# A change to a kernel

A Trainium2 kernel in raw Bass. Each change is traced through the code before it is run; then its result is given, and at the end why.

## The inputs

From the reference program:

~~~python
kernel_name = 'mk_seq_preln_d1_jaxref_r8_3473b1'
~~~

The reference program's inputs, by name, type and shape:

~~~text
L0_attn_tokens: float32 [16, 256, 128]
L0_attn_Wqg: float32 [128, 1280]
L0_attn_Wkv: float32 [128, 1280]
L0_attn_Wout: float32 [1024, 128]
L0_ffn_gate_kernel: float32 [128, 16]
L0_ffn_gate_bias: float32 [16]
L0_ffn_w_gate: float32 [16, 128, 64]
L0_ffn_w_up: float32 [16, 128, 64]
L0_ffn_w_down: float32 [16, 64, 128]
L0_ffn_sw_gate: float32 [128, 128]
L0_ffn_sw_up: float32 [128, 128]
L0_ffn_sw_down: float32 [128, 128]
~~~

## The kernel

This version passes the check below. Parts that the changes do not touch are left out, as marked.

~~~python
import math
from contextlib import ExitStack
import concourse.bass as bass
from concourse import mybir
F32 = mybir.dt.float32
F32R = mybir.dt.float32r
I32 = mybir.dt.int32
ALU = mybir.AluOpType
ACT = mybir.ActivationFunctionType
AX = mybir.AxisListType
P = 128
EPS_LN = 1e-5
# ... lines 13 to 17 left out
def kernel_body(nc, tokens, Wqg, Wkv, Wout, gate_kernel, gate_bias,
                               w_gate, w_up, w_down, sw_gate, sw_up, sw_down, out):
    B, N, D = tokens.shape
    E, _, M = w_gate.shape
    T = N // P
    DV = 64
    H = Wout.shape[0] // DV
    DK = Wqg.shape[1] // H - DV
    NP = H // 2
    EC = E // 2
    FC = EC + 1
    NG = 4
    EG = E // NG
    TOP_K = 4
    HK = H * DK
    HV = H * DV
    SLOTS = NP
    assert D == P and T == 2 and DK == 16 and 2 * M == P and 2 * DV == P and H == E == 16 and FC == 9
    SKIP = ("-", "skip", 0)
    FILL = [
# ... lines 38 to 42 left out
        [("O", "y", 0), ("O", "y", 1), ("L", "qk", 0)],
        [("F", "gu", 6), ("L", "qk", 1), ("L", "v", 0), ("F", "gu", 7)],
# ... lines 45 to 50 stand in the diff
             ("O", "rB", 0), ("O", "rB", 1), ("F", "cT", 0), ("F", "gu", 8), ("O", "rB", 2), ("O", "rB", 3), ("F", "cB", 0),
             ("O", "y", 0), ("F", "cB", 1), ("O", "y", 1), ("F", "cB", 2), ("F", "cB", 3), ("O", "x2T", 0), SKIP],
# ... lines 53 to 59 left out
    def fill(s):
        return ENDS.get(s, FILL)
    def order(s):
# ... lines 63 to 69 stand in the diff
        return (j - 1) % FC if b == B - 1 else j
# ... lines 71 to 76 left out
    def stages(s):
        on = {k for k, d in OFFSET.items() if k != "N" and 0 <= s + d < B}
        return on | {"N"} if on & {"P", "O"} else on
    FIRST_STEP, LAST_STEP = -2, B + 2
    with ExitStack() as ctx:
        def sb(name, shape, dt=F32):
            return ctx.enter_context(nc.sbuf_tensor(name, shape, dt))
        def sem(name):
            return ctx.enter_context(nc.semaphore(name))
        wqk = [sb(f"wqk_{k}", [P, 2 * HK], F32R) for k in ("hi", "lo")]
        wv = [sb(f"wv_{k}", [P, HV], F32R) for k in ("hi", "lo")]
        wg = [sb(f"wg_{k}", [P, HV], F32R) for k in ("hi", "lo")]
        weg = [sb(f"weg_{k}", [P, FC * P], F32R) for k in ("hi", "lo")]
        weu = [sb(f"weu_{k}", [P, FC * P], F32R) for k in ("hi", "lo")]
# ... lines 91 to 96 left out
        pick = sb("pick", [P, 3 * H])
        head16 = sb("head16", [P, 32])
        sel = sb("sel", [P, NP, P], F32R)
        lower = sb("lower", [P, NG, NG])
# ... lines 101 to 108 stand in the diff
        xh, xl = ([sb(f"{name}{q}", [P, N], F32R) for q in range(2)] for name in ("xh", "xl"))
        qk_parts = sb("qk_parts", [P, 2, 2, 2, N], F32R)
        qk_sq = sb("qk_sq", [P, 2, 2, N])
        qkt = [sb(f"qkt{q}", [P, 2, NP, N], F32R) for q in range(2)]
        qk_rows = [nc.dram_tensor(f"qk_rows{q}", [2 * 2 * NP * 2 * DK, N], F32, kind="Internal").ap() for q in range(2)]
        v = [sb(f"v{m}", [P, T, HV]) for m in range(3)]
        r = [sb(f"r{k}", [P, 2 * N]) for k in range(2)]
        p = [sb(f"p{k}", [P, 2 * N]) for k in range(4)]
# ... lines 117 to 124 stand in the diff
        xn2 = sb("xn2", [P, T, D])
# ... lines 126 to 131 stand in the diff
        def activations(b):
            return it_last if b == B - 1 else it
        o_sb = sb("o_sb", [P, T, D])
        st1, mv1 = sb("st1", [P, T, 6]), sb("mv1", [P, T, 2])
        st2, mv2 = sb("st2", [P, T, 6]), sb("mv2", [P, T, 2])
        minus_half = sb("minus_half", [P, 1])
        var1, rstd1 = sb("var1", [P, T]), sb("rstd1", [P, T])
# ... lines 139 to 142 left out
        ssqk = sb("ssqk", [P, T, 2 * H])
        n2 = ss[:, NS:]
        rk2, vs = sb("rk2", [P, T, H]), sb("vs", [P, T, H])
        rq2 = [sb(f"rq2_{q}", [P, T, H]) for q in range(2)]
# ... lines 147 to 154 left out
        ps_s = [ctx.enter_context(nc.psum_tensor(f"ps_s{k}", [P, 512], F32)) for k in range(2)]
        ps_a = ctx.enter_context(nc.psum_tensor("ps_a", [P, 512], F32))
        ps_d = ctx.enter_context(nc.psum_tensor("ps_d", [P, 512], F32))
        ps_f = [ctx.enter_context(nc.psum_tensor(f"ps_f{k}", [P, 512], F32)) for k in range(4)]
# ... lines 159 to 171 left out
        eq, comb = scratch(240, [T, NG, NG]), scratch(272, [T, E])
        repl = scratch(304, [T, EB])
# ... lines 174 to 180 stand in the diff
        out_stored = sem("out_stored")
        consts_pool, consts_dve = sem("consts_pool"), sem("consts_dve")
        w_hi, w_lo = sem("w_hi"), sem("w_lo")
        done = {k: sem(f"{k}_done") for k in JOBS}
        read = {k: sem(f"{k}_read") for k in JOBS}
        scores_done, values_done = sem("scores_done"), sem("values_done")
        relu_done, probs_done = sem("relu_done"), sem("probs_done")
# ... lines 188 to 193 stand in the diff
        n_ready, tanh_n, r_ready = sem("n_ready"), sem("tanh_n"), sem("r_ready")
        ln2_ready, x2h_ready = sem("ln2_ready"), sem("x2h_ready")
        silu_done, c_ready = sem("silu_done"), sem("c_ready")
        c_stored, c_spread, it_scaled, ch_t = sem("c_stored"), sem("c_spread"), sem("it_scaled"), sem("ch_t")
        pool_gated = sem("pool_gated")
        ch_l, ch_p, ch_o, ch_n, ch_f = (sem(f"ch_{k}") for k in "lponf")
# ... lines 200 to 206 left out
        def wait(eng, semaphore, value):
            if not isinstance(value, int) or value > 0:
                eng.wait_ge(semaphore, value)
# ... lines 210 to 215 stand in the diff
        def _(sp):
            def load_x(b, q):
                sp.dma_start(x_in[q][:], tokens[b].rearrange("(t p) d -> p t d", p=P)).then_inc(x_loaded[q], 16)
            load_x(0, 0)
# ... lines 220 to 239 stand in the diff
            def load_qk(q):
                rows = qk_rows[q].rearrange("(l a k e d) n -> l a e d k n", l=2, a=2, e=2, d=DK)
                both = qk_rows[q].rearrange("(l m e d) n -> l e d m n", l=2, e=2, d=DK)
                for e in range(2):
                    for slot in range(4):
                        at = 64 * e + DK * slot
                        dst = qkt[q][at:at + DK, :, :, :].bitcast(F32)
                        lq, lk = slot // 2, slot % 2
                        if lq == lk:
                            sp.dma_start(dst.rearrange("p a k n -> p (a k) n"), both[lq, e]).then_inc(qk_loaded[q], 16)
                        else:
                            sp.dma_start(dst[:, 0], rows[lq, 0, e]).then_inc(qk_loaded[q], 16)
                            sp.dma_start(dst[:, 1], rows[lk, 1, e]).then_inc(qk_loaded[q], 16)
# ... lines 253 to 261 left out
            def step(s, q, on, at):
# ... lines 263 to 266 left out
                if "A" in on:
                    wait(sp, read["y"], 2 * (s - 1))
                    sp.dma_start(x_res[q][:], tokens[s].rearrange("(t p) d -> p t d", p=P)).then_inc(x_back[q], 16)
                if "F" in on and at < B:
                    spread_combine(s - 2)
                if "L" in on:
                    b = s + 2
# ... lines 274 to 284 stand in the diff
        @block.gpsimd
        def _(pool):
            n = [0]
            def built(ins):
                n[0] += 1
                ins.then_inc(consts_pool, 1)
                pool.wait_ge(consts_pool, n[0])
            built(pool.memset(minus_half[:], -0.5))
# ... lines 293 to 316 stand in the diff
                for j in range(FC):
                    if gated_by_pool(b, j):
                        part = activations(b)[:, chunk(b, j), :]
                        pool.wait_ge(read["gu"], FC * b + j + 1)
                        pool.tensor_tensor(part, part, cb[:, j % NP, :], ALU.mult).then_inc(pool_gated, 1)
            def scale_values(b, half, ts):
                pool.wait_ge(vs_ready, b + 1)
                pool.wait_ge(read["v"], 4 * b + 4)
                for t in ts:
                    view = v[b % 3][:, t, half * 512:(half + 1) * 512].rearrange("p (h d) -> p h d", d=DV)
                    scale = vs[:, t, half * NP:(half + 1) * NP]
                    pool.tensor_tensor(view, view, broadcast(scale, [P, NP, DV], 2), ALU.mult).then_inc(v_normed, 1)
            def step(s, q, on, at):
                if at in (B, B + 1):
                    gate_up_copies(s - 2)
# ... lines 332 to 346 stand in the diff
                    if k == 6 and "O" in on:
                        pool.wait_ge(ch_n, 3 * s)
                        root(rstd2, var2, rstd2_ready)
                    if "F" in on and at < B and k in (5, 6, 7):
                        b = s - 2
                        for j in ((0, 1), (2,), (3,))[k - 5]:
# ... lines 353 to 355 left out
                            pool.tensor_tensor(part, part, cb[:, 2 * j:2 * j + 2, :], ALU.mult).then_inc(it_scaled, 1)
            run_flat(step)
# ... lines 358 to 375 stand in the diff
                    for t in range(T):
                        last = pe.transpose(ps[:, tok[t]], xn[:, t, :], ident[:])
                elif kind == "qk":
                    if j == 0:
                        pe.wait_ge(xh_ready, b + 1)
                        pe.wait_ge(read["xT"], b + 1)
# ... lines 382 to 387 stand in the diff
                elif kind == "g":
# ... lines 389 to 391 left out
                elif kind == "ones":
                    sums = []
# ... lines 394 to 471 left out
            def wait_for_bank(n, s, at):
                m, d = n - 4, 0
                while True:
# ... lines 475 to 477 left out
                    stage, kind, j = order(at + d)[m]
                    if stage in stages(at + d):
                        break
                    if at + d < FIRST_STEP:
                        return
# ... lines 483 to 490 stand in the diff
                            wait(pe, relu_done, 16 * b + 2 * k + e - 1)
                        rows = slice(64 * e, 64 * e + 64)
# ... lines 493 to 495 left out
                        if t == T - 1:
# ... lines 497 to 503 stand in the diff
                    for stage, kind, j in fill(at)[k]:
                        if kind == "y2" and at == B + 2:
# ... lines 506 to 508 left out
                        elif stage in on:
# ... lines 510 to 519 stand in the diff
                        if k in (0, 4):
# ... lines 521 to 532 left out
        def _(act):
            act.wait_ge(consts_pool, 1)
            act.activation(carrier2[:], minus_half[0:1, 0:1], ACT.Silu)
# ... lines 536 to 577 stand in the diff
                    act.wait_ge(done[kind], count)
                    act.activation(v[b % 3][:, j // 2, (j % 2) * 512:(j % 2 + 1) * 512], ps[:], ACT.Copy)
                    wait(act, sums_done, 4 * b + j - 1)
                    act.activation(squares_at(j), ps[:], ACT.Square).then_inc(read[kind], 1)
# ... lines 582 to 607 left out
                elif kind == "gu":
# ... lines 609 to 611 left out
                    act.activation(activations(b)[:, chunk(b, j), :], ps[:, 0:N], ACT.Silu).then_inc(silu_done, 1)
                    if gated_by_pool(b, j):
                        wait(act, pool_gated, gated_so_far(b, j) - NP)
                        act.activation(cb[:, j % NP, :], ps[:, N:2 * N], ACT.Copy).then_inc(read[kind], 1)
# ... lines 616 to 646 stand in the diff
            class Chain:
                def __init__(self, semaphore, per, b):
                    self.semaphore, self.per, self.b, self.n = semaphore, per, b, 0
                def __call__(self, ins, apart=False):
                    self.n += 1
                    assert self.n <= self.per
                    ins.then_inc(self.semaphore, 1)
                    dve.wait_ge(self.semaphore, self.b * self.per + self.n)
                    if apart:
                        dve.memset(carrier[:], 0.0)
                def end(self):
                    assert self.n == self.per, self.n
# ... lines 659 to 662 left out
            def newton(link):
                m, y, t = ss[:], roots, half_m[:]
                link(dve.tensor_tensor(t, m, y, ALU.mult))
                link(dve.scalar_tensor_tensor(out=t, in0=t, scalar=-0.5, in1=y, op0=ALU.mult, op1=ALU.mult))
                link(dve.scalar_tensor_tensor(out=y, in0=t, scalar=1.5, in1=y, op0=ALU.add, op1=ALU.mult))
            NORM_OPS, P_OPS, O_OPS, F_OPS = 11, 2, 4, 17
            def row_stats(link, x, st, mv, var):
                for t in range(T):
                    last = dve.bn_stats(st[:, t, :], x[:, t, :])
                link(last, apart=True)
                for t in range(T):
                    last = dve.bn_aggr(mv[:, t, :], st[:, t, :])
                link(last)
                link(dve.tensor_scalar(var[:], mv[:, :, 1], EPS_LN, None, ALU.add))
            copies = [0]
            def normed_rows(which, x, mv, rstd, dst, ready):
                seen = rstd_seen[which]
                copies[0] += 1
                dve.tensor_copy(seen, rstd[:]).then_inc(rstd_copied, 1)
                dve.wait_ge(rstd_copied, copies[0])
                for t in range(T):
                    last = dve.scalar_tensor_tensor(out=dst[:, t, :], in0=x[:, t, :], scalar=mv[:, t, 0:1],
                                                    in1=seen[:, t:t + 1].broadcast_to([P, D]),
                                                    op0=ALU.subtract, op1=ALU.mult)
                last.then_inc(ready, 1)
            n = [0]
            def built(ins):
                n[0] += 1
                ins.then_inc(consts_dve, 1)
                dve.wait_ge(consts_dve, n[0])
# ... lines 693 to 702 left out
                last = dve.memset(lower[:, g, 0:g], 1.0)
# ... lines 704 to 733 stand in the diff
                dve.wait_ge(read["v"], 4 * b + j + 1)
                dve.tensor_reduce(ssv[:, t, half * NP:(half + 1) * NP],
                                  squares_at(j).rearrange("p (h d) -> p h d", d=DV), AX.X, ALU.add)\
                   .then_inc(sums_done, 1)
            def head_sums(P_on, O_on, s):
                dve.wait_ge(done["nT"], s + 2)
                sums = bank[("nT", 0)][:, 0:T * 3 * H].rearrange("p (t h) -> p t h", t=T)
                if O_on:
                    last = dve.tensor_copy(n2.rearrange("p (t h) -> p t h", t=T), sums[:, :, 0:H])
                if P_on:
                    last = dve.tensor_scalar(ssqk[:], sums[:, :, H:3 * H], MIN_NORM2, None, ALU.max)
                last.then_inc(read["nT"], 1)
            def norms_start(link, P_on, O_on, s):
                if P_on:
                    dve.wait_ge(sums_done, 4 * s + 8)
                dve.wait_ge(read["nT"], s + 2)
                seed(link)
            def head_norms(link, b, c):
                c = c[:].rearrange("p t h -> p (t h)")
                link(dve.tensor_tensor(n_too, n2, rn2, ALU.mult))
# ... lines 754 to 763 stand in the diff
                dve.wait_ge(tanh_n, b + 1)
# ... lines 765 to 767 left out
            def split(link, dst, src, ready):
                hi = dst[:, :, 0, :]
# ... lines 770 to 825 left out
            def step(s, q, on, at):
# ... lines 827 to 837 left out
                        dve.tensor_tensor(part, bank[("gu", c)][:, N:2 * N], part, ALU.mult).then_inc(read["gu"], 1)
# ... lines 839 to 843 left out
                        dve.tensor_tensor(part, bank[("rB", j)][:].rearrange("p (c n) -> p c n", n=N), part, ALU.mult)\
# ... lines 845 to 860 left out
                        dve.tensor_tensor(o_sb[:, t, :], bank[("y2", t)][:, 0:D], x1[pq][:, t, :], ALU.add)\
# ... lines 862 to 871 left out
                def gated_heads(k):
                    if ("A" in on and k > 0) or (O and k == 0):
                        pair, ab = (k - 1, s) if k > 0 else (NP - 1, b)
                        dve.wait_ge(a2_done, 8 * ab + pair + 1)
                        dve.wait_ge(gate_ready, 4 * ab + pair // 2 + 1)
                        part = heads3[ab % 3][:, pair, :]
                        dve.tensor_tensor(part, ps_a[:, 0:N], part, ALU.mult).then_inc(aw_done, 1)
# ... lines 879 to 895 left out
                    dve.tensor_tensor(x2l[:], bank[("x2T", 0)][:, 0:N], x2h[:].bitcast(F32), ALU.subtract)\
# ... lines 897 to 926 left out
                def last_experts():
# ... lines 928 to 936 left out
                    gate_up([7])
# ... lines 938 to 943 stand in the diff
                    return last_experts()
                for k in range(SLOTS):
# ... lines 946 to 980 left out
                    if k == 3:
# ... lines 982 to 987 left out
                        if L_on:
# ... lines 989 to 996 stand in the diff
                        if O:
# ... lines 998 to 1000 left out
                        gated_heads(k)
# ... lines 1002 to 1017 stand in the diff
                            residual_row(1)
# ... lines 1019 to 1024 stand in the diff
                        gated_heads(k)
                        if F:
# ... lines 1027 to 1034 stand in the diff
                            second_norm()
                        if F:
# ... lines 1037 to 1063 left out
~~~

## The check

Each version is built for the chip and then run in the instruction-level simulator with its race detector on. The run must end, and the outputs must be finite and agree with the reference within bounds. A version can fail by a data race, a semaphore race, a deadlock, NaN or inf, wrong values, a read of memory that it has not written, or a refusal by the build. The simulator fills memory that was never written with NaN and refuses most reads of bytes that still belong to an earlier tile.

## Change 1, to the kernel above

~~~diff
--- before.py
+++ after.py
@@ -45,6 +45,26 @@
         [("L", "v", 1), ("F", "gu", 8), ("O", "x2T", 0), ("L", "v", 2), SKIP, SKIP],
     ]
     ENDS = {
+        -2: [
+            [("L", "xT", 0)], [("L", "qk", 0), ("L", "qk", 1), ("L", "v", 0)], [("L", "qs", 0), ("L", "ks", 0)],
+            [("L", "v", 1), SKIP], [], [], [], [],
+        ],
+        -1: [
+            [("N", "ones", 0), ("P", "v", 2)], [("P", "v", 3), ("N", "nT", 0)], [("P", "qs", 1), ("P", "ks", 1)],
+            [("L", "xT", 0), ("P", "g", 0)], [], [], [], [],
+        ],
+        0: [
+            [("A", "qs", 2), ("A", "ks", 2), ("A", "g", 1)], [("A", "qs", 3), ("A", "ks", 3), ("P", "qk", 0)],
+            [("P", "qk", 1), ("P", "v", 0), ("A", "g", 2)], [("P", "v", 1), ("P", "v", 2), ("A", "g", 3)],
+            [("P", "v", 3), ("N", "ones", 0), ("L", "xT", 0)], [("N", "nT", 0), ("L", "qk", 0), ("L", "qk", 1)],
+            [("P", "g", 0), ("L", "v", 0), ("P", "g", 1)], [("L", "v", 1), ("L", "v", 2), SKIP],
+        ],
+        1: [
+            [("A", "g", 2), ("P", "v", 3), ("N", "ones", 0)], [("N", "nT", 0), ("A", "g", 3)], [("F", "gu", 0), ("P", "g", 0), ("P", "g", 1)],
+            [("P", "g", 2), ("O", "rT", 0)], [("O", "rB", 0), ("O", "rB", 1), ("O", "rB", 2), ("L", "xT", 0), ("O", "rB", 3)],
+            [("P", "g", 3), ("O", "y", 0), ("O", "y", 1), ("L", "qk", 0)], [("L", "qk", 1), ("L", "v", 0)],
+            [("L", "v", 1), ("O", "x2T", 0), ("L", "v", 2)],
+        ],
         B: [
             [("F", "lg", 0), ("N", "ones", 0), ("D", "y2", 0), ("N", "nT", 0), ("D", "y2", 1), ("F", "gu", 0), ("F", "gu", 1),
              ("F", "gu", 2), ("F", "gu", 3), ("F", "gu", 4), ("F", "gu", 5), ("O", "rT", 0), ("F", "gu", 6), ("F", "gu", 7),
@@ -63,7 +83,7 @@
         return [job for slot in fill(s) for job in slot]
     assert all(len(plan) == SLOTS and sum(len(slot) for slot in plan) % 4 == 0 for plan in (FILL, *ENDS.values()))
     OFFSET = {"L": 2, "P": 1, "N": 1, "A": 0, "O": -1, "F": -2, "D": -3}
-    JOBS = {"xT": 1, "qk": 2, "v": 4, "g": 4, "ones": 1, "nT": 1, "rT": 1, "rB": 4, "y": 2,
+    JOBS = {"xT": 1, "qk": 2, "qs": NP // 2, "ks": NP // 2, "v": 4, "g": 4, "ones": 1, "nT": 1, "rT": 1, "rB": 4, "y": 2,
             "x2T": 1, "lg": 1, "gu": FC, "cD": 1, "cT": 1, "cB": 4, "y2": 2}
     BY_DMA = B - 2
     def chunk(b, j):
@@ -101,8 +121,7 @@
         big = sb("big", [P, 4 * NP * N])
         a2 = big[:, 0:NP * N].rearrange("p (c n) -> p c n", n=N)
         heads3 = [big[:, m * NP * N:(m + 1) * NP * N].rearrange("p (c n) -> p c n", n=N) for m in (1, 2, 3)]
-        raw_experts = 4 * NP * N - 2 * FC * P
-        assert 2 * (HK + HV) <= 2 * NP * N <= raw_experts
+        assert 2 * (HK + HV) <= 2 * NP * N
         x_in = [sb(f"x_in{q}", [P, T, D]) for q in range(2)]
         x_res = [sb(f"x_res{q}", [P, T, D]) for q in range(2)]
         xn = sb("xn", [P, T, D])
@@ -117,8 +136,9 @@
         rs = sb("rs", [P, T, 2, H])
         rt, ct = sb("rt", [P, N], F32R), sb("ct", [P, N], F32R)
         sq = sb("sq", [P, 2 * 512])
-        selraw = sq[:, 0:NP * P].rearrange("p (c n) -> p c n", n=P)
+        selraw = big[:, 3 * NP * N:3 * NP * N + NP * P].rearrange("p (c n) -> p c n", n=P)
         comb_rows, ctr, cb = sb("comb_rows", [P, T, E]), sb("ctr", [E, N]), sb("cb", [P, NP, N])
+        qk_spread = qkt[1][:, 0].rearrange("p (a l c) n -> p a l (c n)", a=2, l=2)
         c_rows = nc.dram_tensor("c_rows", [2, NP * N], F32, kind="Internal").ap()
         x1 = [sb(f"x1_{q}", [P, T, D]) for q in range(2)]
         n2row = sb("n2row", [P, N])
@@ -126,6 +146,8 @@
         x2t = xn2[:].rearrange("p t d -> p (t d)")
         x2h, x2l = sb("x2h", [P, N], F32R), sb("x2l", [P, N], F32R)
         it = sb("it", [P, FC, N])
+        raw_experts = it[:].rearrange("p c n -> p (c n)")
+        assert FC * N == 2 * FC * P
         cs = sb("cs", [P, T, 2, E])
         it_last = big[:, 2 * NP * N:2 * NP * N + FC * N].rearrange("p (c n) -> p c n", n=N)
         assert (B - 1) % 3 == 0
@@ -174,7 +196,8 @@
         bank = {}
         def place_banks(s):
             bank.clear()
-            bank.update({job[1:]: ps_f[n % 4] for n, job in enumerate(order(s)) if job != SKIP})
+            for n, job in enumerate(order(s)):
+                bank[job] = bank[job[1:]] = ps_f[n % 4]
         x_loaded, x_back = ([sem(f"{name}{q}") for q in range(2)] for name in ("x_loaded", "x_back"))
         w_loaded = [sem(f"w_loaded{k}") for k in range(4)]
         c_loaded = sem("c_loaded")
@@ -188,6 +211,7 @@
         a2_done, aw_done = sem("a2_done"), sem("aw_done")
         ln1_ready, xh_ready, rstd1_ready, rstd2_ready = sem("ln1_ready"), sem("xh_ready"), sem("rstd1_ready"), sem("rstd2_ready")
         qk_squared = sem("qk_squared")
+        wg_low, high_copied = sem("wg_low"), sem("high_copied")
         qk_stored, qk_loaded = [sem(f"qk_stored{q}") for q in range(2)], [sem(f"qk_loaded{q}") for q in range(2)]
         sums_done, vs_ready, v_normed = sem("sums_done"), sem("vs_ready"), sem("v_normed")
         gate_ready = sem("gate_ready")
@@ -210,6 +234,10 @@
         def broadcast(ap, shape, at):
             return ap.unsqueeze(at).broadcast_to(shape)
         QK_LOADS = 12 * 16
+        def moved_by_dma(b):
+            return (b + 1) // 2
+        def low_parts_alone(b):
+            return b in (1, 2)
         def squares_at(j):
             return sq[:, (j % 2) * 512:(j % 2 + 1) * 512]
         @block.sync
@@ -220,20 +248,20 @@
             sp.dma_start(big[:, 0:HK + HV], Wqg).then_inc(w_loaded[0], 16)
             sp.dma_start(big[:, HK + HV:2 * (HK + HV)], Wkv).then_inc(w_loaded[3], 16)
             load_x(1, 1)
-            base = raw_experts
-            for w, sw in ((w_gate, sw_gate), (w_up, sw_up)):
-                k = 1 if w is w_gate else 2
-                sp.dma_start(big[:, base:base + E * M].rearrange("p (e m) -> p e m", m=M),
-                             w.rearrange("e h m -> h e m")).then_inc(w_loaded[k], 16)
-                sp.dma_start(big[:, base + E * M:base + FC * P], sw).then_inc(w_loaded[k], 16)
-                base += FC * P
             sp.dma_start(wout[:], Wout.rearrange("(c p) n -> p c n", p=P)).then_inc(c_loaded, 16)
             sp.dma_start(wdown[:, 0:EC, :], w_down.rearrange("(c e) m h -> (e m) c h", e=2)).then_inc(c_loaded, 16)
             sp.dma_start(wdown[:, EC, :], sw_down).then_inc(c_loaded, 16)
             sp.dma_start(wroute[:], gate_kernel).then_inc(c_loaded, 16)
             sp.dma_start(bias[:], gate_bias.rearrange("(a e) -> a e", a=1).broadcast_to([P, E])).then_inc(c_loaded, 16)
+            def load_experts():
+                base = 0
+                for k, w, sw in ((1, w_gate, sw_gate), (2, w_up, sw_up)):
+                    sp.dma_start(raw_experts[:, base:base + E * M].rearrange("p (e m) -> p e m", m=M),
+                                 w.rearrange("e h m -> h e m")).then_inc(w_loaded[k], 16)
+                    sp.dma_start(raw_experts[:, base + E * M:base + FC * P], sw).then_inc(w_loaded[k], 16)
+                    base += FC * P
             def store_qk(b, q):
-                wait(sp, qk_loaded[q], (b - q) * (QK_LOADS // 2))
+                wait(sp, qk_loaded[q], moved_by_dma(b - 2) * QK_LOADS)
                 rows = qk_rows[q].rearrange("(l p) n -> p l n", p=P)
                 sp.dma_start(rows, qk_parts[:].rearrange("p l a c n -> p (l a c) n").bitcast(F32))\
                   .then_inc(qk_stored[q], 16)
@@ -274,11 +302,14 @@
                     if b + 2 < B:
                         sp.wait_ge(ln1_ready, b + 1)
                         load_x(b + 2, q)
-                    sp.wait_ge(read["qk"], 2 * b + 2)
-                    store_qk(b, q)
-                    sp.wait_ge(qk_stored[q], (b - q) * 8 + 16)
-                    wait(sp, scores_done, 16 * (b - 1))
-                    load_qk(q)
+                    if b > 0:
+                        sp.wait_ge(read["qk"], 2 * b + 2)
+                        store_qk(b, q)
+                        sp.wait_ge(qk_stored[q], moved_by_dma(b) * 16)
+                        wait(sp, scores_done, 16 * (b - 1))
+                        load_qk(q)
+                    if b == 1:
+                        load_experts()
             for s in range(FIRST_STEP, LAST_STEP + 1):
                 step(s, s % 2, stages(s), s)
             sp.wait_ge(out_stored, 16 * B)
@@ -293,24 +324,40 @@
             built(pool.memset(ident[:], 0.0))
             built(pool.affine_select(out=ident[:], in_=ident[:], compare_op=ALU.not_equal, fill=1.0, base=0,
                                      pattern=[[-1, P]], channel_multiplier=1))
-            def tables():
+            built(pool.memset(pick[:], 0.0))
+            view = pick[:, 0:H].rearrange("p (a j e) -> p a j e", j=4, e=2)
+            built(pool.affine_select(out=view, in_=view, compare_op=ALU.not_equal, fill=1.0, base=0,
+                                     pattern=[[-2, 2], [-32, 4], [-1, 2]], channel_multiplier=1))
+            view = pick[:, H:3 * H].rearrange("p (c j) -> p c j", j=8)
+            built(pool.affine_select(out=view, in_=view, compare_op=ALU.not_equal, fill=1.0, base=-8,
+                                     pattern=[[-32, 4], [-1, 8]], channel_multiplier=1))
+            built(pool.memset(head16[:], 1.0))
+            built(pool.affine_select(out=head16[:], in_=head16[:], compare_op=ALU.is_ge, fill=0.0, base=8 * DK,
+                                     pattern=[[-DK, 32]], channel_multiplier=1))
+            built(pool.affine_select(out=head16[:], in_=head16[:], compare_op=ALU.is_ge, fill=0.0, base=DK - 1 - 8 * DK,
+                                     pattern=[[DK, 32]], channel_multiplier=-1))
+            built(pool.memset(qkt[1][:, 0].bitcast(F32), 0.0))
+            for a in range(2):
+                for l in range(2):
+                    view = qk_spread[:, a, l].rearrange("p (m k d) -> p m k d", k=4, d=DK)
+                    view = view[:, :, 2 * l:2 * l + 2] if a == 0 else view[:, :, l::2]
+                    built(pool.affine_select(out=view, in_=view.bitcast(F32), compare_op=ALU.not_equal, fill=1.0, base=0,
+                                             pattern=[[-DK, 2 * NG], [0, 2], [-1, DK]], channel_multiplier=1))
+            def select_table():
                 built(pool.memset(selraw, 0.0))
                 for part in range(2):
                     view = selraw.rearrange("k c (e m) -> k c e m", e=2)
                     built(pool.affine_select(out=view, in_=view, compare_op=ALU.not_equal, fill=1.0, base=-H * part,
                                              pattern=[[-2, NP], [-1, 2], [0, DV]], channel_multiplier=1))
-                built(pool.memset(pick[:], 0.0))
-                view = pick[:, 0:H].rearrange("p (a j e) -> p a j e", j=4, e=2)
-                built(pool.affine_select(out=view, in_=view, compare_op=ALU.not_equal, fill=1.0, base=0,
-                                         pattern=[[-2, 2], [-32, 4], [-1, 2]], channel_multiplier=1))
-                view = pick[:, H:3 * H].rearrange("p (c j) -> p c j", j=8)
-                built(pool.affine_select(out=view, in_=view, compare_op=ALU.not_equal, fill=1.0, base=-8,
-                                         pattern=[[-32, 4], [-1, 8]], channel_multiplier=1))
-                built(pool.memset(head16[:], 1.0))
-                built(pool.affine_select(out=head16[:], in_=head16[:], compare_op=ALU.is_ge, fill=0.0, base=8 * DK,
-                                         pattern=[[-DK, 32]], channel_multiplier=1))
-                built(pool.affine_select(out=head16[:], in_=head16[:], compare_op=ALU.is_ge, fill=0.0, base=DK - 1 - 8 * DK,
-                                         pattern=[[DK, 32]], channel_multiplier=-1))
+            def low_gate_weights():
+                pool.wait_ge(w_hi, 4)
+                hi, lo = (w[:].rearrange("p (h c) -> p h c", c=DV) for w in wg)
+                pool.tensor_tensor(lo, big[:, 0:HK + HV].rearrange("p (h c) -> p h c", h=H)[:, :, DK:], hi.bitcast(F32),
+                                   ALU.subtract).then_inc(wg_low, 1)
+            def square(s, h):
+                wait(pool, values_done, 8 * s + (h - 4) // 2 + 1)
+                pool.wait_ge(relu_done, 16 * s + h + 1)
+                pool.tensor_tensor(p[h % 4][:], r[h % 2][:], r[h % 2][:], ALU.mult).then_inc(probs_done, 1)
             def root(dst, src, ready):
                 pool.tensor_tensor(dst[:], src[:], minus_half[:].broadcast_to([P, T]), ALU.pow).then_inc(ready, 1)
             def gate_up_copies(b):
@@ -332,15 +379,17 @@
                 for k in range(SLOTS):
                     if "A" in on:
                         for h in (2 * k, 2 * k + 1):
-                            wait(pool, values_done, 8 * s + (h - 4) // 2 + 1)
-                            pool.wait_ge(relu_done, 16 * s + h + 1)
-                            pool.tensor_tensor(p[h % 4][:], r[h % 2][:], r[h % 2][:], ALU.mult).then_inc(probs_done, 1)
-                    if k == 1 and "L" in on:
+                            if (at, k) != (0, 0):
+                                square(s, h)
+                    if k == (0 if at < 0 else 1) and "L" in on:
                         pool.wait_ge(ch_l, 3 * (s + 3))
                         root(rstd1, var1, rstd1_ready)
-                    if k == 1 and at == FIRST_STEP:
-                        tables()
-                    if "P" in on and k == 4:
+                    if (at, k) == (-1, 1):
+                        select_table()
+                        square(0, 0)
+                        square(0, 1)
+                        low_gate_weights()
+                    if "P" in on and k == (7 if at == 0 else 4):
                         scale_values(s + 1, 0, (0, 1))
                     if "A" in on and k in (0, 1):
                         scale_values(s, 1, (k,))
@@ -358,18 +407,20 @@
         @block.tensor
         def _(pe):
             pe.wait_ge(consts_pool, 3)
-            weights = {"qk": 2, "v": 3, "g": 4, "gu": 6, "lg": 7, "y": 7, "y2": 7}
+            weights = {"qk": 2, "v": 3, "lg": 4, "y": 4, "y2": 4, "gu": 6}
             def three(dst, stat, mov):
                 pe.matmul(dst, stat[0], mov[0], start=True, stop=False)
                 pe.matmul(dst, stat[0], mov[1], start=False, stop=False)
                 return pe.matmul(dst, stat[1], mov[0], start=False, stop=True)
             def filler(stage, kind, j, s, q, on, at):
                 b = s + OFFSET[stage]
-                ps = bank[(kind, j)]
+                ps = bank[(stage, kind, j)]
                 pb = 1 - q
-                xb = q if stage == "L" else pb
+                xb = b % 2
                 if at < 3 and kind in weights:
-                    pe.wait_ge(w_lo, weights[kind])
+                    pe.wait_ge(w_lo, j + 1 if kind == "qk" else weights[kind])
+                if at < 3 and kind == "g":
+                    pe.wait_ge(wg_low, 1)
                 tok = [slice(t * P, (t + 1) * P) for t in range(T)]
                 if kind == "xT":
                     pe.wait_ge(ln1_ready, b + 1)
@@ -382,6 +433,16 @@
                     for c in range(2):
                         cols = slice(j * HK + c * P, j * HK + (c + 1) * P)
                         last = three(ps[:, c * N:(c + 1) * N], (wqk[0][:, cols], wqk[1][:, cols]), (xh[xb][:], xl[xb][:]))
+                elif kind in ("qs", "ks"):
+                    a, m = 0 if kind == "qs" else 1, 2 * j
+                    if j == 0:
+                        pe.wait_ge(consts_pool, 14)
+                        pe.wait_ge(read["qk"], 2)
+                    for c in range(2):
+                        rows = slice((m + c) % NG * P, ((m + c) % NG + 1) * P)
+                        for l in range(2):
+                            last = pe.matmul(ps[:, c * N:(c + 1) * N], qk_spread[:, a, l, rows],
+                                             qk_parts[:, l, a, (m + c) // NG, :], start=(l == 0), stop=(l == 1))
                 elif kind == "v":
                     half = slice((j % 2) * 512, (j % 2 + 1) * 512)
                     last = three(ps[:, :], (xh[xb][:, tok[j // 2]], xl[xb][:, tok[j // 2]]), (wv[0][:, half], wv[1][:, half]))
@@ -483,8 +544,11 @@
                     m -= 4
                 wait(pe, read[kind], nth(kind, s + d + OFFSET[stage]) * JOBS[kind] + j + 1)
             def scores(b, q, k):
-                if k == 0:
-                    pe.wait_ge(qk_loaded[q], (b - q) * (QK_LOADS // 2) + QK_LOADS)
+                if b == 0 and k % 2 == 0:
+                    pe.wait_ge(read["qs"], k // 2 + 1)
+                    pe.wait_ge(read["ks"], k // 2 + 1)
+                elif k == 0:
+                    pe.wait_ge(qk_loaded[q], moved_by_dma(b) * QK_LOADS)
                 for t in range(T):
                     for e in range(2):
                         if t == 0:
@@ -497,7 +561,8 @@
                             last.then_inc(scores_done, 1)
             def step(s, q, on, at):
                 if at == FIRST_STEP + 1:
-                    pe.wait_ge(consts_pool, 12)
+                    pe.wait_ge(consts_pool, 9)
+                if at == 1:
                     pe.wait_ge(consts_dve, 3)
                 n = 0
                 for k in range(SLOTS):
@@ -510,10 +575,12 @@
                             wait_for_bank(n, s, at)
                             filler(stage, kind, j, s, q, on, at)
                         n += 1
+                    if (at, k) == (FIRST_STEP, 2):
+                        scores(0, 0, 0)
                     if k < SLOTS - 1:
                         if "A" in on:
                             scores(s, q, k + 1)
-                    elif "A" in stages(at + 1):
+                    elif "A" in stages(at + 1) and at >= 0:
                         scores(s + 1, 1 - q, 0)
                     if "A" in on:
                         wait(pe, aw_done, 8 * s + k)
@@ -536,42 +603,51 @@
             act.wait_ge(w_loaded[0], 16)
             gq = big[:, 0:HK + HV].rearrange("p (h c) -> p h c", h=H)
             kv = big[:, HK + HV:2 * (HK + HV)].rearrange("p (h c) -> p h c", h=H)
-            base = raw_experts
             def heads(w, c):
                 return w.rearrange("p (h c) -> p h c", c=c)
             act.activation(heads(wqk[0][:, 0:HK], DK), gq[:, :, 0:DK], ACT.Copy).then_inc(w_hi, 1)
-            act.wait_ge(w_loaded[3], 16)
-            act.activation(heads(wqk[0][:, HK:2 * HK], DK), kv[:, :, 0:DK], ACT.Copy).then_inc(w_hi, 1)
-            def value_weights():
+            def key_value_weights():
+                act.wait_ge(w_loaded[3], 16)
+                act.activation(heads(wqk[0][:, HK:2 * HK], DK), kv[:, :, 0:DK], ACT.Copy).then_inc(w_hi, 1)
                 act.activation(heads(wv[0][:], DV), kv[:, :, DK:], ACT.Copy).then_inc(w_hi, 1)
+            def gate_weights():
                 act.activation(heads(wg[0][:], DV), gq[:, :, DK:], ACT.Copy).then_inc(w_hi, 1)
-                act.wait_ge(consts_dve, 3)
             def expert_weights():
                 act.wait_ge(w_loaded[1], 32)
-                act.activation(weg[0][:], big[:, base:base + FC * P], ACT.Copy).then_inc(w_hi, 1)
+                act.activation(weg[0][:], raw_experts[:, 0:FC * P], ACT.Copy).then_inc(w_hi, 1)
                 act.wait_ge(w_loaded[2], 32)
-                act.activation(weu[0][:], big[:, base + FC * P:base + 2 * FC * P], ACT.Copy).then_inc(w_hi, 1)
-            def gates(j, s, q):
-                b = s + 1
+                act.activation(weu[0][:], raw_experts[:, FC * P:2 * FC * P], ACT.Copy).then_inc(w_hi, 1)
+            def rectify(s, k):
+                for h in (2 * k, 2 * k + 1):
+                    wait(act, probs_done, 16 * s + h - 1)
+                    act.wait_ge(scores_done, 16 * s + h + 1)
+                    act.activation(r[h % 2][:], ps_s[h % 2][:], ACT.Relu).then_inc(relu_done, 1)
+            def gates(stage, j, s):
+                b = s + OFFSET[stage]
                 dst = heads3[b % 3][:, 2 * j:2 * j + 2, :]
                 act.wait_ge(read["g"], 4 * b + j + 1)
                 act.activation(dst, dst, ACT.Tanh).then_inc(gate_ready, 1)
             def evacuate(stage, kind, j, s, q):
                 b = s + OFFSET[stage]
                 pq = 1 - q
-                ps = bank[(kind, j)]
+                ps = bank[(stage, kind, j)]
                 count = nth(kind, b) * JOBS[kind] + j + 1
                 if kind == "xT":
                     wait(act, done["g"], 4 * (b - 1))
                     act.wait_ge(done[kind], count)
-                    act.activation(xh[q][:], ps[:, 0:N], ACT.Copy).then_inc(xh_ready, 1)
+                    act.activation(xh[b % 2][:], ps[:, 0:N], ACT.Copy).then_inc(xh_ready, 1)
                 elif kind == "qk":
-                    wait(act, qk_stored[pq], (b - pq) * 8 + 8)
+                    whole = ps[:].rearrange("p (c n) -> p c n", n=N)
+                    if not low_parts_alone(b):
+                        wait(act, qk_stored[1 - b % 2], moved_by_dma(b - 1) * 16)
+                        act.wait_ge(done[kind], count)
+                        act.activation(qk_parts[:, 0, j, :, :], whole, ACT.Copy)
                     act.wait_ge(done[kind], count)
-                    whole = ps[:].rearrange("p (c n) -> p c n", n=N)
-                    act.activation(qk_parts[:, 0, j, :, :], whole, ACT.Copy)
                     wait(act, done["ones"], b)
                     act.activation(qk_sq[:, j, :, :], whole, ACT.Square).then_inc(qk_squared, 1)
+                elif kind == "qs":
+                    act.wait_ge(done[kind], count)
+                    act.activation(qkt[0][:, 0, 2 * j:2 * j + 2, :], ps[:].rearrange("p (c n) -> p c n", n=N), ACT.Copy)                       .then_inc(read[kind], 1)
                 elif kind == "v":
                     if j == 0:
                         wait(act, values_done, 8 * (b - 2))
@@ -616,31 +692,36 @@
             def step(s, q, on, at):
                 for k in range(SLOTS):
                     if "A" in on:
-                        for h in (2 * k, 2 * k + 1):
-                            wait(act, probs_done, 16 * s + h - 1)
-                            act.wait_ge(scores_done, 16 * s + h + 1)
-                            act.activation(r[h % 2][:], ps_s[h % 2][:], ACT.Relu).then_inc(relu_done, 1)
+                        if (at, k) != (0, 0):
+                            rectify(s, k)
                     if ("A" in on and k > 0) or ("O" in on and k == 0):
                         pair, b = (k - 1, s) if k > 0 else (NP - 1, s - 1)
                         if pair == 0:
-                            wait(act, done["ones"], s + 2)
                             if at == 0:
-                                act.wait_ge(w_lo, 4)
+                                act.wait_ge(w_lo, 3)
+                                act.wait_ge(wg_low, 1)
+                            else:
+                                wait(act, done["ones"], s + 2)
                         act.wait_ge(values_done, 8 * b + pair + 1)
                         act.activation(a2[:, pair, :], ps_a[:, 0:N], ACT.Square).then_inc(a2_done, 1)
-                    if at == -1 and k == 4:
+                    if at == 1 and k == 4:
                         expert_weights()
                     for stage, kind, j in fill(at)[k]:
                         if stage in on:
                             evacuate(stage, kind, j, s, q)
-                        if (kind, j) == ("qk", 1) and at == FIRST_STEP:
-                            value_weights()
+                            if kind == "g" and stage == "A":
+                                gates(stage, j, s)
+                        if (kind, j) == ("xT", 0) and at == FIRST_STEP:
+                            key_value_weights()
+                        if (kind, j) == ("v", 3) and at == FIRST_STEP + 1:
+                            rectify(0, 0)
+                            gate_weights()
                         if (kind, j) == ("gu", 2 if at == B else 0) and "O" in on:
                             act.wait_ge(n_ready, s)
                             act.activation(nn[:], nn[:], ACT.Tanh).then_inc(tanh_n, 1)
                     for stage, kind, j in fill(at)[k - 1] if k > 0 else ():
-                        if kind == "g" and stage in on:
-                            gates(j, s, q)
+                        if kind == "g" and stage in on and stage == "P":
+                            gates(stage, j, s)
             run_flat(step)
         @block.vector
         def _(dve):
@@ -704,30 +785,39 @@
             built(last)
             gq = big[:, 0:HK + HV].rearrange("p (h c) -> p h c", h=H)
             kv = big[:, HK + HV:2 * (HK + HV)].rearrange("p (h c) -> p h c", h=H)
-            base = raw_experts
             def rest(k, w, raw, c):
                 dve.wait_ge(w_hi, k)
                 lo, hi = w[1], w[0]
                 if c:
                     lo, hi = lo.rearrange("p (h c) -> p h c", c=c), hi.rearrange("p (h c) -> p h c", c=c)
                 dve.tensor_tensor(lo, raw, hi.bitcast(F32), ALU.subtract).then_inc(w_lo, 1)
-            def query_key_weights():
-                rest(1, [w[:, 0:HK] for w in wqk], gq[:, :, 0:DK], DK)
-                rest(2, [w[:, HK:2 * HK] for w in wqk], kv[:, :, 0:DK], DK)
-            def value_weights():
-                rest(3, [w[:] for w in wv], kv[:, :, DK:], DV)
-                rest(4, [w[:] for w in wg], gq[:, :, DK:], DV)
-                dve.wait_ge(w_lo, 4)
-                dve.wait_ge(consts_pool, 12)
+            def select_table():
+                dve.wait_ge(consts_pool, 17)
                 built(dve.tensor_copy(sel[:], selraw))
             def expert_weights():
-                rest(5, [w[:] for w in weg], big[:, base:base + FC * P], 0)
-                rest(6, [w[:] for w in weu], big[:, base + FC * P:base + 2 * FC * P], 0)
+                rest(5, [w[:] for w in weg], raw_experts[:, 0:FC * P], 0)
+                rest(6, [w[:] for w in weu], raw_experts[:, FC * P:2 * FC * P], 0)
+            def route_bias():
                 dve.wait_ge(c_loaded, 80)
                 dve.tensor_scalar(bias_too, bias[:], 0.5, None, ALU.add).then_inc(w_lo, 1)
-            def low_parts(j, b):
+                dve.wait_ge(w_lo, 4)
+            def spread_keys(j):
+                dve.wait_ge(done["ks"], j + 1)
+                dve.tensor_copy(qkt[0][:, 1, 2 * j:2 * j + 2, :], bank[("ks", j)][:].rearrange("p (c n) -> p c n", n=N))                   .then_inc(read["ks"], 1)
+            def low_parts(j, b, stage="L"):
+                ps = bank[(stage, "qk", j)]
+                if low_parts_alone(b):
+                    if b == 1:
+                        dve.wait_ge(done["qs"], NP // 2)
+                        dve.wait_ge(done["ks"], NP // 2)
+                    else:
+                        dve.wait_ge(qk_stored[1], 16)
+                    dve.wait_ge(done["qk"], 2 * b + j + 1)
+                    dve.tensor_copy(qk_parts[:, 0, j, :, :], ps[:].rearrange("p (c n) -> p c n", n=N))\
+                       .then_inc(high_copied, 1)
+                    dve.wait_ge(high_copied, 2 * b - 2 + j + 1)
                 dve.wait_ge(qk_squared, 2 * b + j + 1)
-                dve.tensor_tensor(qk_parts[:, 1, j, :, :], bank[("qk", j)][:].rearrange("p (c n) -> p c n", n=N),
+                dve.tensor_tensor(qk_parts[:, 1, j, :, :], ps[:].rearrange("p (c n) -> p c n", n=N),
                                   qk_parts[:, 0, j, :, :].bitcast(F32), ALU.subtract).then_inc(read["qk"], 1)
             def sums(j, b):
                 t, half = divmod(j, 2)
@@ -754,10 +844,13 @@
                 dve.tensor_tensor(nn[:], n_too, c, ALU.mult).then_inc(n_ready, 1)
                 link(dve.scalar_tensor_tensor(out=bound, in0=c, scalar=INV_EPS, in1=rn2, op0=ALU.mult, op1=ALU.min))
                 dve.wait_ge(n_ready, b + 1)
+            def query_key_norms(link, c):
+                dve.reciprocal(c[:], ssqk[:, :, 0:H])
+                link(dve.reciprocal(rk2[:], ssqk[:, :, H:2 * H]))
             def value_scales(link, b, c):
                 link(dve.tensor_scalar(rnv, rnv, INV_EPS, None, ALU.min))
-                dve.reciprocal(c[:], ssqk[:, :, 0:H])
-                link(dve.reciprocal(rk2[:], ssqk[:, :, H:2 * H]))
+                if b > 0:
+                    query_key_norms(link, c)
                 wait(dve, v_normed, 4 * b)
                 dve.tensor_tensor(vs[:], rnv, rk2[:], ALU.mult).then_inc(vs_ready, 1)
             def head_scales(link, b):
@@ -938,6 +1031,90 @@
                     scale_hidden([2])
                     gate_up([8])
                     scale_hidden([3])
+                def low_x():
+                    dve.wait_ge(xh_ready, s + 3)
+                    dve.tensor_tensor(xl[q][:], bank[("xT", 0)][:, 0:N], xh[q][:].bitcast(F32), ALU.subtract)\
+                       .then_inc(read["xT"], 1)
+                def row_norms():
+                    wait(dve, done["xT"], s + 2)
+                    dve.wait_ge(rstd1_ready, s + 3)
+                    normed_rows(1, x_in[q], mv1, rstd1, xn, ln1_ready)
+                def later_rows(link):
+                    dve.wait_ge(x_loaded[1 - q], 16)
+                    row_stats(link, x_in[1 - q], st1, mv1, var1)
+                    link.end()
+                def first_step():
+                    dve.wait_ge(x_loaded[q], 16)
+                    row_stats(link_l, x_in[q], st1, mv1, var1)
+                    link_l.end()
+                    row_norms()
+                    rest(1, [w[:, 0:HK] for w in wqk], gq[:, :, 0:DK], DK)
+                    low_x()
+                    rest(2, [w[:, HK:2 * HK] for w in wqk], kv[:, :, 0:DK], DK)
+                    rest(3, [w[:] for w in wv], kv[:, :, DK:], DV)
+                    low_parts(0, 0)
+                    low_parts(1, 0)
+                    later_rows(Chain(ch_l, 3, 1))
+                    spread_keys(0)
+                    sums(0, 0)
+                    sums(1, 0)
+                def second_step():
+                    row_norms()
+                    head_sums(True, False, s)
+                    dve.wait_ge(read["nT"], 1)
+                    query_key_norms(link_p, rq2[pq])
+                    sums(2, 0)
+                    sums(3, 0)
+                    norms_start(link_norms, True, False, s)
+                    newton(link_norms)
+                    newton(link_norms)
+                    newton(link_norms)
+                    value_scales(link_p, 0, rq2[pq])
+                    link_p.end()
+                    spread_keys(1)
+                    low_x()
+                def first_heads():
+                    spread_keys(2)
+                    gated_heads(1)
+                    later_stats()
+                    spread_keys(3)
+                    low_parts(0, 1, "P")
+                    gated_heads(2)
+                    low_parts(1, 1, "P")
+                    sums(0, 1)
+                    gated_heads(3)
+                    sums(1, 1)
+                    sums(2, 1)
+                    row_norms()
+                    gated_heads(4)
+                    sums(3, 1)
+                    low_x()
+                    select_table()
+                    gated_heads(5)
+                    head_sums(True, False, s)
+                    low_parts(0, 2)
+                    low_parts(1, 2)
+                    norms_start(link_norms, True, False, s)
+                    newton(link_norms)
+                    gated_heads(6)
+                    newton(link_norms)
+                    newton(link_norms)
+                    value_scales(link_p, 1, rq2[pq])
+                    link_p.end()
+                    sums(0, 2)
+                    gated_heads(7)
+                    sums(1, 2)
+                def later_stats():
+                    dve.wait_ge(x_loaded[q], (s + 2 - q) * 8 + 16)
+                    row_stats(link_l, x_in[q], st1, mv1, var1)
+                    link_l.end()
+                    route_bias()
+                if at == FIRST_STEP:
+                    return first_step()
+                if at == FIRST_STEP + 1:
+                    return second_step()
+                if at == 0:
+                    return first_heads()
                 if at == B:
                     return last_heads()
                 if at == B + 1:
@@ -989,8 +1166,6 @@
                             wait(dve, done["xT"], s + 2)
                             dve.wait_ge(rstd1_ready, s + 3)
                             normed_rows(1, x_in[q], mv1, rstd1, xn, ln1_ready)
-                        if at == FIRST_STEP:
-                            query_key_weights()
                         if F:
                             gate_up([4])
                     if k == 4:
@@ -1002,16 +1177,11 @@
                         if O:
                             scale_heads([2])
                         if L_on:
-                            dve.wait_ge(xh_ready, s + 3)
-                            dve.tensor_tensor(xl[q][:], bank[("xT", 0)][:, 0:N], xh[q][:].bitcast(F32), ALU.subtract)\
-                               .then_inc(read["xT"], 1)
+                            low_x()
                         if O:
                             scale_heads([3])
                     if k == 5:
                         gated_heads(k)
-                        if at == -1:
-                            expert_weights()
-                            dve.wait_ge(w_lo, 7)
                         if O:
                             dve.wait_ge(x_back[pq], (b - pq) * 8 + 16)
                             residual_row(0)
@@ -1019,6 +1189,8 @@
                             dve.wait_ge(read["y"], 2 * b + 2)
                             row_stats(link_n, x1[pq], st2, mv2, var2)
                             link_n.end()
+                        if at == 1:
+                            expert_weights()
                         if L_on:
                             low_parts(0, s + 2)
                     if k == 6:
@@ -1027,8 +1199,6 @@
                             gate_up([6])
                         if L_on:
                             low_parts(1, s + 2)
-                        if at == FIRST_STEP:
-                            value_weights()
                         if L_on:
                             sums(0, s + 2)
                         if O:
~~~

### Trace

1. Hunks in order.
- ENDS gains plans for -2, -1, 0 and 1. JOBS gains `qs` and `ks`, 4 jobs each.
- `raw_experts` becomes a view of `it`. `selraw` moves from `sq` to `big` columns 6144..7167. `qk_spread` aliases `qkt[1][:, 0]`.
- `place_banks` also keys by stage. New semaphores: `wg_low`, `high_copied`, and through JOBS a `done` and a `read` each for `qs` and `ks`. `moved_by_dma` and `low_parts_alone` are added.
- SP: batch 0 skips the DRAM trip, new thresholds, `load_experts` at b == 1.
- Pool: tables reordered, `select_table`, `low_gate_weights`, `square`, earlier `root`.
- PE: `qs`/`ks` matmuls, scores for batch 0 in step -2, new const waits.
- ACT: weight copies split up, `rectify`, `gates(stage, ...)`, the `qk` and `qs` branches.
- DVE: `first_step`, `second_step`, `first_heads`, `spread_keys`, `low_parts` with its own copy.

2. Plan sizes. Step -2 is 1+3+2+2 = 8 and step -1 is 2+2+2+2 = 8. Step 0 is eight times 3 = 24. Step 1 is 3+2+3+2+5+4+2+3 = 24. All divide by 4, so the four-bank rotation continues across steps. Step 0 holds `("P","g",1)` and `("A","g",1)`, and two `("qk",0)`; `evacuate`, `filler` and `low_parts` read the stage key, so the overwritten short key is harmless there.

3. Pool constants: `minus_half` 1, `ident` 2-3, `pick` 4-6, `head16` 7-9, spread memset 10, four selects 11-14, `select_table` 15-17. The other engines' waits are 1, 3, 9, 14 and 17. They match.

4. Is the spread matrix right? Column 64m+16k+d gets 1 where p = 16m+d. For a = 0 part l fills slots 2l and 2l+1; for a = 1 it fills `l::2`. `load_qk` has `lq, lk = slot // 2, slot % 2`, the same map. Pair m+c uses block (m+c)%4 of columns and chunk (m+c)//4 of `qk_parts`: heads 2(m+c), 2(m+c)+1 with 8 heads per chunk. Every row receives one nonzero term, unused slots are zeroed, and each c group closes before the next `start`. Operands are F32R on both sides in SBUF, output is 512 fp32 in one bank. Values agree.

5. Does `load_qk(1)` overwrite `qk_spread` early? For b = 1 the `scores_done` threshold is 0. But `sp.wait_ge(read["qk"], 4)` follows `low_parts(1, 1)`, preceded by `dve.wait_ge(done["qs"], NP // 2)` and the `ks` wait. All eight spread jobs are complete, so the alias is safe.

6. Counts of `moved_by_dma`: b = 1,2,3,4 give 1,1,2,2; b = 0 and -1 give 0. One `load_qk` is 2*(2+4) = 12 DMAs, 192. `store_qk(3)` waits 192 on queue 1. ACT for b = 3 waits `qk_stored[0]` at 16, the store of batch 2. DVE for b = 2 waits `qk_stored[1]` at 16 before refilling `qk_parts`. `high_copied` reaches 1,2 for b = 1 and 3,4 for b = 2, as its wait formula asks.

7. Raw weights in `big`. Wqg is 0..1279 and Wkv 1280..2559. `a2` is 0..2047: ACT waits `w_lo` 3 and `wg_low` 1 before pair 0. Gate job 0 of batch 0 writes 2048..2559, still Wkv; its matmul follows value jobs on PE that waited `w_lo` 3, so `rest(3)` has read it. The `w_hi` order is 1,2,3,4 then 5,6; `w_lo` is 1,2,3, bias 4, experts 5,6; PE's table matches.

8. `selraw` lies in `heads3[2]`, first used by batch 2's gates in step 1. PE has waited `consts_dve` 3 at step 1; the DVE table copy is in step 0. Its full value of 3 rests on left-out builds, but that count is what the earlier wait used. `it` takes experts by DMA (2304 columns, exactly its size) and is first rewritten by `gu` of batch 0 in step 2, after `w_lo` 6.

9. Row statistics. `later_rows` brings `ch_l` to 6, which Pool awaits at step -1, k = 0. Does it overwrite `mv1` while `normed_rows` reads it? `low_x` lies between, waiting `xh_ready` 1, which follows `ln1_ready` 1. Ordered. Step 0 waits `x_loaded[0]` at 32, the second load.

10. Step -2 and -1 liveness. PE: `xT`, `qk` twice, `v`0, `qs`0, `ks`0, then scores needing `read["ks"]` 1; DVE reaches `spread_keys(0)` after `low_parts` and `later_rows`, none needing scores. Step -1: `ks`1 takes `v`2's bank, freed by ACT; ACT does `rectify(0, 0)` after `v`3, with scores 1 and 2 done, then `gate_weights`; Pool squares 0 and 1 then waits `w_hi` 4; PE `g`0 waits `wg_low`. Progress holds.

11. Step 0, by DVE order. `spread_keys(2)` frees the bank of `qk`0. `gated_heads(1)` needs values of pair 0. `low_parts(1,1)` frees `v`2's bank before `gated_heads(3)`. ACT `v`2 wants `sums_done` 5, given by `sums(0, 1)`. `row_norms` precedes `gated_heads(4)`, as PE runs `xT` in slot 4 before values of pair 4. `low_parts(0,2)` wants `qk_squared` 5, ACT slot 5, after `ones` 2. `v`0 of batch 2 wants `sums_done` 7. `value_scales` wants `v_normed` 4, reached at Pool k = 1; Pool awaits `vs_ready` 2 at k = 7. `gate_ready` for pairs 2, 4, 6 comes from `A` jobs in slots 0, 2, 3. No cycle appears.

12. Link counts: `P_OPS` = 2. Batch 0 takes one in `query_key_norms` and one in `value_scales`; batch 1 takes both in `value_scales`. Norms: two links expected from `seed` (left out) plus nine.

13. Step 1: `xT` of batch 3 waits `done["g"]` 8, met by `A g` 3 in slot 1, so `xh[1]` is free. The `rB`0,1,2, `xT`, `rB`3 order matches `scale_heads([2])`, `low_x`, `scale_heads([3])`. `("F","gu",0)` stays in the plan although F is off, so ACT's tanh still triggers.

14. A shared PSUM bank. For b = 1, 2 ACT waits only `done["qk"]` and `done["ones"]` before its `Square` of `ps`, and DVE `tensor_copy` of the same `ps` waits `done["qk"]`. Nothing orders these two reads. The Trainium skill's PSUM page says two engines on one bank and quadrant collide on the chip, reads against reads included. No bytes are written by either, so an overlap-based data-race test finds no conflicting pair; whether the simulator models read-read collisions is not printed. The later subtraction and the bank's reuse are ordered by `qk_squared` and `read["qk"]`. This stays an open risk.

15. Weighing. Counts, aliases and the slot walk close. The riskiest new memory access is `load_qk(1)` over `qk_spread`, closed by `dve.wait_ge(done["qs"], NP // 2)` and its `ks` twin. The concurrent bank reads of step 14 are the only candidate failure, and would show as a bank conflict. The left-out lines add some doubt. A pass is forecast, with B as the alternative.

Verdict before the run: it passes the check (chance of passing: 64 in 100).

### Result

The version failed with a data race.

~~~text
PsumBankConflict: PSUM bank conflict (core 0): DVE READ(ps_f1) and the earlier Activation READ(ps_f1) both use PSUM bank 5, partitions 0-31, and nothing orders them: the earlier instruction is Activation instruction #34 and engine DVE is only synchronized with Activation instructions through #32.
Prior Instruction I-7199 : ACT Activation wait:S[ones_done]>=1 out=[dt.float32@qk_sq_set:[[1024, 128], [1, 512]]] in=[dt.float32@ps_f1_set:[[512, 128], [1, 512]], 0, 1, 0] func=ActivationFunctionType.Square  update:S[qk_squared]++1
Current Instruction I-9656 : DVE TensorCopy wait:S[qk_done]>=3 out=[dt.float32r@qk_parts_set:[[2048, 128], [1, 512]]] in=[dt.float32@ps_f1_set:[[512, 128], [1, 512]]]  update:S[high_copied]++1
~~~

## Trying a fix

Step 14 of the trace names this fault: ACT's `Square` (#34, `I-7199`) and DVE's `tensor_copy` (`I-9656`, `qk_done` at 3, so b = 1, j = 0) both read `ps_f1`, while DVE is synchronized only through ACT #32. The copy needs `qk_squared` first.

~~~diff
--- before.py
+++ after.py
@@ -807,4 +807,5 @@
             def low_parts(j, b, stage="L"):
                 ps = bank[(stage, "qk", j)]
+                dve.wait_ge(qk_squared, 2 * b + j + 1)
                 if low_parts_alone(b):
                     if b == 1:
@@ -817,5 +818,4 @@
                        .then_inc(high_copied, 1)
                     dve.wait_ge(high_copied, 2 * b - 2 + j + 1)
-                dve.wait_ge(qk_squared, 2 * b + j + 1)
                 dve.tensor_tensor(qk_parts[:, 1, j, :, :], ps[:].rearrange("p (c n) -> p c n", n=N),
                                   qk_parts[:, 0, j, :, :].bitcast(F32), ALU.subtract).then_inc(read["qk"], 1)
~~~

Both DVE reads of the bank now follow the matching `Square`, for j = 0 and 1 and for batches 1 and 2. The wait keeps its count and already stood in `low_parts`. `Square` needs no `high_copied` increment, so moving the wait adds no cycle. No storage or semaphore total changes. The remaining risk is a second fault hidden behind the first, in the reordered start-up steps or in left-out lines. Chance of passing: 77 in 100.

The patched version passed the check.

The run confirms the order: with `qk_squared` awaited before `tensor_copy`, the check reports no conflict and no second fault. The patched version was not run on a chip. It is a cure, and the overlap of `Square` and the copy, which was the fault itself, is what it gives up; DVE keeps the copy. The `done["qk"]` wait left in `low_parts` is now implied. Making ACT's `Square` wait for `high_copied` in batches 1 and 2 would be another place; it was not run.

## Why change 1 failed

The deciding rule is the message's: two engines on one PSUM bank and the same partitions need an order, reads included. Before the change ACT did both the high copy and the square, in its own order, and DVE's first read of the bank stood behind `dve.wait_ge(qk_squared, 2 * b + j + 1)`. For batches 1 and 2 the change gives the high copy to DVE, ahead of that wait. On a chip (not run), the Trainium skill's PSUM page reports that overlapping ScalarE and VectorE reads of one bank and quadrant raise `PSUM_COLLISION` and mostly return wrong data.

The trace in hindsight. Step 14 named the right pair and found that "Nothing orders these two reads". It argued that "an overlap-based data-race test finds no conflicting pair", noted that nothing printed says whether the simulator models such collisions, and left the pair as an open risk. The check as printed does not limit its race detector to bytes written, and the PSUM page cited in the same step counts reads against reads.

Step 11 walked `low_parts(1,1)` and `low_parts(0,2)` for progress only and not for the banks they share with ACT, and it did not mention `low_parts(0, 1, "P")`, the call in the message. Step 15 is where the judgement went wrong: it called `load_qk(1)` the riskiest new access, treated the unordered bank reads as a mere candidate, and forecast a pass.

To carry over. When a change moves a PSUM read from one engine to another, check that a completion semaphore orders it against every other engine's access to the same bank and quadrant, reads included; a shared wait on the producing matmul does not.
